# A change to a kernel

A Trainium2 kernel in raw Bass. Each change is traced through the code before it is run; then its result is given, and at the end why.

## The inputs

The reference program's inputs, by name, type and shape:

~~~text
L0_attn_a_x: float32 [8, 1024, 256]
L0_attn_a_in_proj_w: float32 [1024, 256]
L0_attn_a_in_proj_b: float32 [1024]
L0_attn_a_conv_w: float32 [512, 1, 4]
L0_attn_a_conv_b: float32 [512]
L0_attn_a_x_proj_w: float32 [32, 512]
L0_attn_a_x_proj_b: float32 [32]
L0_attn_a_dt_proj_w: float32 [512, 512]
L0_attn_a_dt_proj_b: float32 [512]
L0_attn_a_A_log: float32 [512, 16]
L0_attn_a_D_param: float32 [512]
L0_attn_a_out_proj_w: float32 [256, 512]
L0_attn_a_out_proj_b: float32 [256]
L0_attn_a_norm_alpha: float32 [256]
L0_attn_a_norm_bias: float32 [256]
L0_attn_a_in_norm_alpha: float32 [256]
L0_attn_a_in_norm_bias: float32 [256]
L0_attn_b_Wq: float32 [256, 256]
L0_attn_b_bq: float32 [256]
L0_attn_b_Wk: float32 [256, 256]
L0_attn_b_bk: float32 [256]
L0_attn_b_Wv: float32 [256, 256]
L0_attn_b_bv: float32 [256]
L0_attn_b_Wo: float32 [256, 256]
L0_attn_b_bo: float32 [256]
L0_ffn_router_w: float32 [16, 256]
L0_ffn_router_b: float32 [16]
L0_ffn_expert_w: float32 [16, 256, 256]
~~~

## The kernel

This version passes the check below. Parts that the changes do not touch are left out, as marked.

~~~python
import math
from contextlib import ExitStack
import concourse.bass as bass
from concourse import mybir
NB, L, D = 8, 1024, 256
E, N, TAPS = 512, 16, 4
P = 128
NT = L // P
NTILES = NB * NT
KD, EB = D // P, E // P
CH = 16
NC = P // CH
SL = CH + 1
ST = EB * N
HT = P // 2
HC = NC // 2
QT = P // 4
QC = NC // 4
RB = 32
X, TOPK = 16, 6
ROUTER = 15
DECAYS = (0, 6, 13, 19, 30, 37, 50, 64, 64)
AHEAD = 64
def build(nc, dram, out):
    f32, bf16 = mybir.dt.float32, mybir.dt.bfloat16
    ALU, ACT, AX = mybir.AluOpType, mybir.ActivationFunctionType, mybir.AxisListType
    ctx = ExitStack()
    with ctx:
        def sb(name, shape, dt=f32):
            return ctx.enter_context(nc.sbuf_tensor(name, shape, dt))
        def sig(name):
            return ctx.enter_context(nc.semaphore(name))
# ... lines 33 to 61 left out
        hb = [sb(f"hb{k}", [P, ST, SL]) for k in range(2)]
        prod = [sb(f"prod{k}", [P, N, EB, QT]) for k in range(2)]
        bbc = [sb(f"bbc{k}", [P, N, HT]) for k in range(2)]
        cbc = [sb(f"cbc{k}", [P, N, HT]) for k in range(2)]
# ... lines 66 to 89 left out
        sq = sb("sq", [P, ST])
# ... lines 91 to 108 left out
        AW = KD * L
        def half_major(h, n):
            return big[h][:, n * AW:(n + 1) * AW].rearrange("p (j l) -> p j l", j=KD)
# ... lines 112 to 116 left out
        ac = sb("ac", [P, 50])
        TG = 512
        NG = L // TG
        def rows_of(bufs, t):
            per = bufs[0].shape[1] * bufs[0].shape[2] // D
            return bufs[t // per][:].rearrange("p a b -> p (a b)")[:, (t % per) * D:(t % per + 1) * D]
        def x_rows(n):
            return rows_of((hb, sz + u)[n // NT % 2], n % NT)
        def x3_rows(n):
            return rows_of((bbc, cbc)[n // NT % 2], n % NT)
        F0, F1, YP, G0, G1 = (ctx.enter_context(nc.psum_tensor(f"ps{k}", [P, 512], f32)) for k in range(5))
        trio = ctx.enter_context(nc.psum_tensor("ps_dA", [P, 3 * 512], f32))
# ... lines 129 to 132 left out
        G = (G0, G1)
        GM, YT = (G0,), G1
        G4 = (G0, G1, F0, F1)
        XP = 512 - P
        QUAD = (BC, YP, F0, F1)
# ... lines 138 to 156 left out
        A = {n: sig("a_" + n) for n in dve_a + act_a + pe_a + sp_a}
        s_wa, s_wc = sig("s_wa"), sig("s_wc")
        M = {n: sig("m_" + n) for n in dve_m + act_m + pool_m + pe_m + sp_m}
        R = {n: sig("x_" + n) for n in dve_x + act_x + pe_x + sp_x}
        R["o"] = (R["o_even"], R["o_odd"])
        A["x"] = (A["x_even"], A["x_odd"])
        def head_start(eng, *groups):
            for d, names in groups:
                for n in names:
                    eng.sem_inc(d[n], AHEAD)
        def tile_of(t, b, r):
            return t[bass.ds(b, 1), bass.ds(r * P, P), :].rearrange("a p d -> p (a d)")
        def flat_tile(t, i):
            v = t.rearrange("b (t p) d -> (b t) p d", p=P)
            return v[bass.ds(i, 1), :, :].rearrange("a p d -> p (a d)")
        def pipeline(eng, step, first=4):
            edge = {-2: "LF", -1: "LFG", 0: "LFGS", 1: "LFGSB", 2: "LFGSBX", NTILES - 3: "FGSBXY",
                    NTILES - 2: "GSBXY", NTILES - 1: "SBXY", NTILES: "BXY", NTILES + 1: "XY", NTILES + 2: "Y"}
            for i in range(-2, first):
                step(i, i % 2, edge.get(i, "LFGSBXY"))
            with eng.Fori(first // 2, NTILES // 2 - 2) as j:
                for k in range(2):
                    step(j * 2 + k, k, "LFGSBXY")
            for i in range(NTILES - 4, NTILES + 2):
                step(i, i % 2, edge.get(i, "LFGSBXY"))
        def min_tiles(n, stages):
            return n if "G" in stages else NTILES
        def products_done(eng, i, c):
            eng.wait_ge(M["prodp"], AHEAD + i * NC + c + 1)
        def merged(slot):
            for b in range(NB + 1):
                for t in range(NT):
                    for p in range(X // 2):
                        slot(b, t, p)
        EARLY = 3
        LATE = (12, 15, 17, 19, 21, 22, 23, 30, 31, 32, 33, 34)
        HELD = len(LATE) - X // 2
        def late_pair(s):
            q = LATE.index(s)
            return (NTILES - 2, X // 2 - HELD + q) if q < HELD else (NTILES - 1, q - HELD)
        def in_time(i, p):
            return not (isinstance(i, int) and i == NTILES + 1 and p >= X // 2 - HELD)
        F2 = (F0, YP)
        def early_tile(i, c, back=0):
            if not isinstance(i, int) or i < NTILES:
                return None
            n = (i - NTILES - 1) * NC + c + EARLY - back
            return n if 0 <= n < NT else None
        def norm_bank(n):
            return (F2 if n < NT else (F0, F1))[n % 2]
        def routed(b, t):
            n = (b - 1) * NT + t + 1
            return n if 0 <= n < NTILES else None
        def flat(t):
            return t[:].rearrange("p a b -> p (a b)")
        def chunk_product(c):
            t0, tq = (c % HC) * CH, (c % QC) * CH
            return (prod[(c // QC) % 2][:].rearrange("p n e t -> p e n t")[:, :, :, tq:tq + CH],
                    hb[c % 2][:].rearrange("p (e n) s -> p e n s", e=EB)[:, :, :, 1:SL],
                    cbc[c // HC][:, :, t0:t0 + CH].rearrange("p (e n) s -> p e n s", e=1).broadcast_to([P, EB, N, CH]))
        block = ctx.enter_context(nc.Block())
        x2d, bcd = dram["x2d"], dram["bcd"]
        @block.sync
        def _(sp):
            for t, n in resident:
                sp.dma_start(t[:], dram[n]).then_inc(s_w, 16)
            head_start(sp, (M, sp_m), (R, sp_x), (A, sp_a))
            sp.wait_ge(M["xn"], AHEAD)
            sp.dma_start(xt[0][:], flat_tile(dram["x"], 0)).then_inc(M["x"], 16)
            sp.dma_start(w_in[:], dram["w_in"]).then_inc(s_win, 16)
            for t, n in heavy:
                sp.dma_start(t[:], dram[n]).then_inc(s_heavy, 16)
            for t, n in rows:
                sp.dma_start(t[:], dram[n]).then_inc(s_w2, 16)
            def passed():
                sp.sem_inc(s_passed, 1)
            def spread_rows(k, w, h):
                return bcd[k, h, w].partition_broadcast(P)
            def step(i, k, stages):
                if "S" in stages:
                    sp.wait_ge(M["bt"], AHEAD + i * NC)
                    sp.dma_start(bbc[1][:], spread_rows(k, 0, 1)).then_inc(M["bb1"], 16)
                if "B" in stages:
                    sp.wait_ge(M["x1"], AHEAD + i - 1)
                    sp.dma_start(xt[1][:], flat_tile(dram["x"], i - 1)).then_inc(M["xr"], 16)
                if "S" in stages:
                    products_done(sp, i - 1, NC - 1)
                    sp.dma_start(cbc[1][:], spread_rows(k, 1, 1)).then_inc(M["cc1"], 16)
                if "L" in stages:
                    sp.wait_ge(M["xn"], AHEAD + i + 3)
                    sp.dma_start(xt[0][:], flat_tile(dram["x"], i + 3)).then_inc(M["x"], 16)
                if "G" in stages:
                    sp.wait_ge(M["bcv"], AHEAD + i + 2)
                    sp.dma_start(bcd[1 - k].rearrange("h w n t -> (w n) h t"),
                                 bcv[:].rearrange("r (h t) -> r h t", h=2)).then_inc(M["bcd"], 16)
                    sp.wait_ge(M["bcd"], AHEAD + (i + 2) * 16)
                    passed()
                    sp.wait_ge(M["bt"], AHEAD + i * NC + HC)
                    sp.dma_start(bbc[0][:], spread_rows(1 - k, 0, 0)).then_inc(M["bb0"], 16)
                    products_done(sp, i, HC - 1)
                    sp.dma_start(cbc[0][:], spread_rows(1 - k, 1, 0)).then_inc(M["cc0"], 16)
                if isinstance(i, int) and i == NTILES:
                    first_batch()
                if "Y" in stages:
                    sp.wait_ge(R["ac"], AHEAD + (i - 2) * (X + 1))
                    sp.dma_start(flat_tile(x2d, i - 3), macc[1 - k][:]).then_inc(R["o"][1 - k], 16)
            def batch(b):
                for n in range(b * NT, (b + 1) * NT):
                    sp.dma_start(x_rows(n), flat_tile(x2d, n)).then_inc(A["x"][b % 2], 16)
            def first_batch():
                products_done(sp, NTILES - 1, NC - 1)
                for k in range(2):
                    sp.wait_ge(R["o"][k], AHEAD + NT // 2 * 16)
                batch(0)
                sp.wait_ge(M["y"], AHEAD + NTILES * 4)
                sp.dma_start(w_a, dram["w_qkvo"]).then_inc(s_wa, 16)
                sp.wait_ge(M["o4"], AHEAD + NTILES)
                sp.dma_start(bo_row[:], dram["bo_row"]).then_inc(s_wc, 16)
                sp.dma_start(hmask, dram["hmask"]).then_inc(s_wc, 16)
            pipeline(sp, step)
            step(NTILES + 2, 0, "Y")
            for k in range(2):
                sp.wait_ge(R["o"][k], AHEAD + NTILES // 2 * 16)
            for b in range(NB + 1):
                if b + 1 < NB:
                    sp.wait_ge(A["x3"], AHEAD + b * NT)
                    batch(b + 1)
                for n in range(max(b - 1, 0) * NT, b * NT):
                    sp.wait_ge(R["ac"], AHEAD + (n + NTILES + 1) * (X + 1))
                    sp.dma_start(flat_tile(out, n), macc[n % 2][:]).then_inc(R["o"][n % 2], 16)
            for k in range(2):
                sp.wait_ge(R["o"][k], AHEAD + NTILES * 16)
        @block.gpsimd
        def _(g):
            head_start(g, (M, pool_m))
            TT = nc.gpsimd.tensor_tensor
            def product(i, k, c):
                g.wait_ge(M["hs"], AHEAD + i * NC + c + 1)
                g.wait_ge(M["cc0" if c < HC else "cc1"], AHEAD + (i + 1) * 16)
                g.wait_ge(M["y"], AHEAD + i * 4 + c // QC - 1)
                dst, states, cc = chunk_product(c)
                TT(dst, states, cc, ALU.mult).then_inc(M["prodp"], 1)
            def inputs(i, k, c):
                g.wait_ge(M["u"], AHEAD + i + 1)
                g.wait_ge(M["bb0" if c < HC else "bb1"], AHEAD + (i + 1) * 16)
                products_done(g, i if c >= 2 else i - 1, (c - 2) % NC)
                t0, half = c * CH, c // HC
                TT(hb[c % 2][:].rearrange("p (e n) s -> p e n s", e=EB)[:, :, :, 1:SL],
                   u[k][:, :, t0:t0 + CH].rearrange("p e (n s) -> p e n s", n=1).broadcast_to([P, EB, N, CH]),
                   bbc[half][:, :, t0 - half * HT:t0 - half * HT + CH].rearrange("p (e n) s -> p e n s", e=1)
                   .broadcast_to([P, EB, N, CH]), ALU.mult).then_inc(M["bt"], 1)
            def extra(i, k, c, stages):
                if c == 1 and "G" in stages:
                    g.wait_ge(M["ldt"], AHEAD + i + 2)
                    g.wait_ge(M["xcv"], AHEAD + i + 2)
                    TT(u[1 - k][:], dt[:], xcv[1 - k][:], ALU.mult).then_inc(M["u"], 1)
                if c == 4 and "G" in stages:
                    g.wait_ge(M["ss"], AHEAD + i + 2)
                    g.wait_ge(M["yg"], AHEAD + (i if "B" in stages else 0))
                    TT(sz[1 - k][:], zt[:], sg[:], ALU.mult).then_inc(M["sz"], 1)
                if c == 5 and "F" in stages:
                    g.wait_ge(M["sx"], AHEAD + i + 3)
                    TT(xcv[k][:], xcv[k][:], sg[:], ALU.mult).then_inc(M["xcv"], 1)
                if c == 7 and "B" in stages:
                    g.wait_ge(M["o4"], AHEAD + i)
                    g.wait_ge(R["ac"], AHEAD + (i - 3) * (X + 1) + 1)
                    TT(x1b[1 - k][:], oo[:], xt[1][:], ALU.add).then_inc(M["x1"], 1)
            def step(i, k, stages):
                for c in range(NC):
                    if c == 0 and "B" in stages:
                        product(i - 1, 1 - k, NC - 1)
                    if c > 0 and "S" in stages:
                        product(i, k, c - 1)
                    if c < NC - 1 and "S" in stages:
                        inputs(i, k, c + 1)
                    extra(i, k, c, stages)
                if "G" in stages:
                    inputs(i + 1, 1 - k, 0)
            g.wait_ge(s_w, 16 * len(resident))
            pipeline(g, step)
        @block.scalar
        def _(a):
            act = nc.scalar.activation
            nc.scalar.preload_act_table_set("natural_log_exp_and_others")
            head_start(a, (M, act_m), (R, act_x), (A, act_a))
            a.wait_ge(s_w, 16 * len(resident))
            a.wait_ge(s_setup, 1)
            act(aneg[:], aneg[:], ACT.Exp).then_inc(s_aexp, 1)
            a.wait_ge(s_setup, 2)
            def decays(i, k, lo, hi):
                if lo == 0:
                    a.wait_ge(M["ldt"], AHEAD + i + 1)
                    a.wait_ge(M["dA"], AHEAD + (i - 1) * NC)
                for s in range(lo, hi):
                    last = act(zr[k][:, s, :], dt[:, s // N, :], ACT.Relu, bias=10.0, scale=aneg[:, s:s + 1])
                if hi == ST:
                    last.then_inc(M["zr"], 1)
            def exponentials(i, k, c):
                if c == 0:
                    a.wait_ge(M["zr"], AHEAD + i + 1)
                a.wait_ge(M["scan"], AHEAD + i * NC + c)
                act(dA3[:, :, 1:SL], zr[k][:, :, c * CH:(c + 1) * CH], ACT.Exp, bias=-10.0).then_inc(M["dA"], 1)
            def squares(i, c):
                q = i * NC + c
                a.wait_ge(M["scan"], AHEAD + q + 1)
                act(sq[:], hb[c % 2][:, :, CH:SL].rearrange("p a b -> p (a b)"), ACT.Square).then_inc(M["sq"], 1)
            def norms(i, c):
                q = i * NC + c
                a.wait_ge(M["nr"], AHEAD + q + 1)
                act(nrl[:], nrs[:], ACT.Ln, bias=1e-12).then_inc(M["nl"], 1)
                a.wait_ge(M["nl"], AHEAD + q + 1)
                a.wait_ge(M["hs"], AHEAD + q)
                act(nf, nrl[:], ACT.Exp, scale=-0.5, bias=math.log(10.0)).then_inc(M["ne"], 1)
            def copy_sums(i, half):
                a.wait_ge(M["y"], AHEAD + i * 4 + 2 * half + 2)
                a.wait_ge(M["yb"], AHEAD + (i - 1) * 2 + half + 1)
                act(yT[:, half * D:(half + 1) * D], YT[:, half * D:(half + 1) * D], ACT.Copy).then_inc(M["yt"], 1)
            def route_norm(n):
                a.wait_ge(R["mv"], AHEAD + n + 1)
                act(ms[:, 0:1], mmv[:, 1:2], ACT.Ln, bias=1e-5).then_inc(R["ln"], 1)
                a.wait_ge(R["ln"], AHEAD + n + 1)
                act(ms[:, 1:2], ms[:, 0:1], ACT.Exp, scale=-0.5).then_inc(R["rs"], 1)
                a.wait_ge(R["nmm"], AHEAD + n + 1)
                a.wait_ge(R["rs"], AHEAD + n + 1)
                act(ms[:, 14:15], ms[:, 13:14], ACT.Identity, scale=ms[:, 1:2]).then_inc(R["nmr"], 1)
            def route_norm2(n, x):
                a.wait_ge(R["nmr"], AHEAD + n + 1)
                a.wait_ge(R["xT"], AHEAD + n)
                act(mxn[:], x, ACT.Identity, bias=ms[:, 14:15], scale=ms[:, 1:2]).then_inc(R["xn"], 1)
            def route_copy(n, k, bank):
                a.wait_ge(R["xT"], AHEAD + n + 1)
                a.wait_ge(R["mm"], AHEAD + (n - 1) * 8)
                act(flat(mxT[k]), bank[:, 0:D], ACT.Copy).then_inc(R["xTs"], 1)
            def route_init(n, k, x, stored):
                a.wait_ge(R["router"], AHEAD + n * ROUTER + 11)
                stored()
                a.wait_ge(R["ac"], AHEAD + n * (X + 1))
                act(macc[k][:], x, ACT.Identity, bias=ms[:, 12:13]).then_inc(R["ac"], 1)
            def route_exp(n):
                a.wait_ge(R["nm"], AHEAD + n + 1)
                act(ex[:, 0:X], lgt[:], ACT.Exp, bias=ms[:, 2:3], accum_out=ms[:, 3:4]).then_inc(R["ex"], 1)
            table = ["ln"]
            def ln_exp():
                if table[0] != "ln":
                    nc.scalar.preload_act_table_set("natural_log_exp_and_others")
                table[0] = "ln"
            def sigmoid(o, x, **kw):
                table[0] = "sigmoid"
                return act(o, x, ACT.Sigmoid, **kw)
            def norm_scale(n):
                k = n % 2
                ln_exp()
                a.wait_ge(A["mv"], AHEAD + n + 1)
                act(sc[:, 2 * k:2 * k + 1], mv[:, k, 1:2], ACT.Ln, bias=1e-5).then_inc(A["ln"], 1)
                a.wait_ge(A["ln"], AHEAD + n + 1)
                act(sc[:, 2 * k + 1:2 * k + 2], sc[:, 2 * k:2 * k + 1], ACT.Exp, scale=-0.5).then_inc(A["rn"], 1)
            def norm_copy(n):
                t = n % NT
                a.wait_ge(A["xT"], AHEAD + n + 1)
                act(xTa[:, :, t * P:(t + 1) * P], norm_bank(n)[:, 0:D].rearrange("p (j l) -> p j l", j=KD),
                    ACT.Copy).then_inc(A["xTs"], 1)
            def step(i, k, stages):
                L_, F, G_, S_, B, X_ = (n in stages for n in "LFGSBX")
# ... lines 420 to 513 left out
            def group(m):
                return m // NG, slice(m % NG * TG, (m % NG + 1) * TG)
            def log_of(b, m, dst, mmd, done, c0):
                j, g = group(m)
                a.wait_ge(A["cv"], AHEAD + b + 1)
                a.wait_ge(A[mmd], AHEAD + b * 4 + m + 1)
                ln_exp()
                act(dst[:, j, g], QUAD[m][:], ACT.Ln, bias=ac[:, c0 + j:c0 + j + 1]).then_inc(A[done], 1)
            def reciprocal_of(b, m, dst, ready, done):
                j, g = group(m)
                a.wait_ge(A[ready], AHEAD + b * 4 + m + 1)
                ln_exp()
                act(dst[:, j, g], dst[:, j, g], ACT.Exp, scale=-1.0).then_inc(A[done], 1)
            def attend(b, s):
                if s < 12:
# ... lines 529 to 531 left out
                    if w < 2:
                        sigmoid(o, QUAD[s % 4][:], bias=bias, accum_out=ac[:, s:s + 1]).then_inc(A["pjs"], 1)
                    else:
                        act(o, QUAD[s % 4][:], ACT.Identity, bias=bias).then_inc(A["pjs"], 1)
# ... lines 536 to 547 left out
                if s == 31:
                    for j in range(KD):
                        a.wait_ge(A["nm"], AHEAD + b + 1)
                        ln_exp()
                        act(xTa[:, j, :], xTa[:, j, :], ACT.Exp, bias=ac[:, 42 + j:43 + j], accum_out=ac[:, 44 + j:45 + j])\
                            .then_inc(A["e"], 1)
                if s in (33, 34):
                    for m in (0, 1) if s == 33 else (2, 3):
                        j, g = group(m)
                        a.wait_ge(A["ci"], AHEAD + b * 4 + m + 1)
                        a.wait_ge(A["ks"], AHEAD + (b + 1) * 4)
                        sigmoid(r2[:, j, g], QUAD[m][:], bias=ac[:, 36 + j:37 + j]).then_inc(A["sa"], 1)
                if 36 <= s < 36 + NT:
                    t = s - 36
                    a.wait_ge(A["kvT"], AHEAD + b * NT + t + 1)
                    act(kv[:, t, :], QUAD[t % 4][:], ACT.Copy).then_inc(A["kvs"], 1)
                if b + 1 < NB and 49 <= s < 49 + NT:
                    norm_scale((b + 1) * NT + s - 49)
                if b + 1 < NB and 52 <= s < 52 + NT:
                    norm_copy((b + 1) * NT + s - 52)
            def slot(b, t, p):
                n, s = routed(b, t), t * (X // 2) + p
                if b < NB and s == 56:
                    attend(b, s)
                if n is not None:
# ... lines 573 to 579 left out
                    if p == 5:
                        ln_exp()
                        route_exp(r)
                if b < NB and s != 56:
                    attend(b, s)
                if b == 0 and t * (X // 2) + p == LATE[HELD - 1]:
                    route_init(NTILES - 1, 1, x1b[1][:], lambda: a.wait_ge(R["o"][1], AHEAD + (NTILES - 2) * 8))
                if n is not None and p == 7:
                    route_init(r, k, x, lambda: a.wait_ge(R["o"][k], AHEAD + (r - k) * 8))
            merged(slot)
        @block.tensor
        def _(pe):
            mm = nc.tensor.matmul
            head_start(pe, (M, pe_m), (R, pe_x), (A, pe_a))
            pe.wait_ge(s_w, 16 * len(resident))
            def sum_states(i, h):
                products_done(pe, i, (h + 1) * QC - 1)
                if h % 2 == 0:
                    pe.wait_ge(M["yt"], AHEAD + i * 2 + h // 2)
                for n in range(N):
                    last = mm(YT[:, h * P:(h + 1) * P], prod[h % 2][:, n, :, :].rearrange("p e t -> p (e t)"), ident[:],
                              start=(h % 2 == 0 and n == 0), stop=(h % 2 == 1 and n == N - 1), is_transpose=True)
                last.then_inc(M["y"], 1)
            def sums_back(i, half):
                pe.wait_ge(M["yt"], AHEAD + i * 2 + half + 1)
                for h in (2 * half, 2 * half + 1):
                    last = mm(YP[:, h * P:(h + 1) * P], yT[:, h * P:(h + 1) * P], ident[:], start=False, stop=(h == 3),
                              is_transpose=True)
                last.then_inc(M["yb"], 1)
            def route(n, k, bank):
                pe.wait_ge(R["xn"], AHEAD + n + 1)
                pe.wait_ge(R["lgb"], AHEAD + n)
                for j in range(KD):
                    last = nc.tensor.transpose(bank[:, j * P:(j + 1) * P], mxn[:, j * P:(j + 1) * P], ident[:])
                last.then_inc(R["xT"], 1)
            def logits(n, k, bank):
                pe.wait_ge(R["xTs"], AHEAD + n + 1)
                for j in range(KD):
                    last = mm(bank[:, D:D + X], mxT[k][:, j, :], w_r[:, j, :], start=(j == 0), stop=(j == KD - 1))
                last.then_inc(R["lg"], 1)
            def experts_mm(n, k, lo, hi, banks, fresh=False):
                for p in range(lo, hi):
                    r = p - len(banks) + (0 if p >= len(banks) else X // 2)
                    if fresh and p < len(banks):
                        pe.wait_ge(R["ac"], AHEAD + n * (X + 1))
                    else:
                        pe.wait_ge(R["ac"], AHEAD + n * (X + 1) + 2 * r + 3 - (0 if p >= len(banks) else X + 1))
                    for j in range(KD):
                        last = mm(banks[p % len(banks)][:], mxT[k][:, j, :], w_x[:, j, p * 512:(p + 1) * 512],
                                  start=(j == 0), stop=(j == KD - 1))
                    last.then_inc(R["mm"], 1)
            def skip(i, k):
                for e in range(EB):
                    mm(YP[:].rearrange("p (h e t) -> p e h t", h=4, e=EB)[:, e, :, :], ddp[:, e, :],
                       xcv[k][:, e, :].rearrange("p (h t) -> p h t", h=4), start=(e == 0), stop=False)
            def transposes(n):
                pe.wait_ge(A["xn"], AHEAD + n + 1)
                pe.wait_ge(A["xTs"], AHEAD + n - 1)
                for j in range(KD):
                    last = nc.tensor.transpose(norm_bank(n)[:, j * P:(j + 1) * P], xn[:, j * P:(j + 1) * P], ident[:])
                last.then_inc(A["xT"], 1)
            def step(i, k, stages):
                F, S_, B, X_, Y = (n in stages for n in "FSBXY")
                if isinstance(i, int) and i == 1:
                    pe.wait_ge(s_w2, 16 * len(rows))
                def pair(c):
                    if c < 7 and Y and in_time(i, c + 1):
                        experts_mm(i - 3, 1 - k, c + 1, c + 2, GM)
                    if c == 7 and X_ and not (isinstance(i, int) and i == NTILES + 1):
                        experts_mm(i - 2, k, 0, 1, GM)
                for c in range(NC):
                    if early_tile(i, c, 1) is not None:
# ... lines 652 to 663 left out
                    if c == 1:
                        if B:
                            sums_back(i - 1, 1)
                        if X_:
                            pe.wait_ge(M["bcv"], AHEAD + min_tiles(i + 2, stages))
                            route(i - 2, k, F1)
                        if isinstance(i, int) and i == -2:
# ... lines 671 to 735 left out
            def by_group(ms_, lhs, src, done, before):
                for m in ms_:
                    j, g = m // NG, m % NG
                    before(m)
                    mm(QUAD[m][:], lhs[j], src[:, j, g * TG:(g + 1) * TG], start=True, stop=True).then_inc(A[done], 1)
            def columns_of(first, done):
                for m in range(4):
                    last = mm(M1[:, m:m + 1], mats[:, first + m, :], c_eps6[:], start=True, stop=True)
                last.then_inc(A[done], 1)
            def attend(b, s):
# ... lines 746 to 798 left out
                    by_group((0, 1) if s == 47 else (2, 3), (mats[:, 8, :], mats[:, 9, :]), r1, "om", lambda m: None)
                if 51 <= s < 51 + NT:
                    t = s - 51
                    pe.wait_ge(A["og"], AHEAD + (b + 1) * 4)
                    pe.wait_ge(A["x2"], AHEAD + b * NT + max(t - 2, 0))
                    for j in range(KD):
                        last = mm((BC, YP, M1)[t % 3][:, 0:D], r2[:, j, t * P:(t + 1) * P], w_a[:, 3, j, :],
                                  start=(j == 0), stop=(j == KD - 1))
                    last.then_inc(A["om2"], 1)
                    if b + 1 < NB:
                        transposes((b + 1) * NT + t)
            def slot(b, t, p):
                n = (b - 1) * NT + t
                if b == 0 and t * (X // 2) + p in LATE:
                    m, q = late_pair(t * (X // 2) + p)
                    experts_mm(m, m % 2, q, q + 1, GM)
                if b > 0:
                    experts_mm(n + NTILES, n % 2, p, p + 1, G4 if b == NB else G, fresh=(b in (1, NB) and t == 0))
                m = routed(b, t)
                if m is not None:
                    if p == 2:
                        route(m + NTILES, m % 2, M0)
                    if p == 4:
                        logits(m + NTILES, m % 2, M0)
                if b < NB:
                    attend(b, t * (X // 2) + p)
            merged(slot)
        @block.vector
        def _(v):
            V = nc.vector
            TT, TS, STT = V.tensor_tensor, V.tensor_scalar, V.scalar_tensor_tensor
            head_start(v, (M, dve_m), (R, dve_x), (A, dve_a))
            V.memset(c_eps6[:], 1e-6)
# ... lines 832 to 836 left out
            def settle():
                v.sem_inc(s_settle, 1)
            def bias4(t):
                return t.rearrange("p (e t) -> p e t", t=1).broadcast_to([P, EB, P])
            def bank4(t):
                return t[:].rearrange("p (e t) -> p e t", e=EB)
            def scan(i, k, c):
                q = i * NC + c
                cur = hb[c % 2]
                v.wait_ge(M["dA"], AHEAD + q + 1)
                v.wait_ge(M["bt"], AHEAD + q + 1)
                v.wait_ge(M["st0"], AHEAD + q)
                states = cur[:].rearrange("p a b -> p (a b)")
                V.tensor_tensor_scan(states, dA, states, 0.0, ALU.mult,
                                     ALU.add).then_inc(M["scan"], 1)
            def reduce(i, c):
                q = i * NC + c
                v.wait_ge(M["sq"], AHEAD + q + 1)
                v.wait_ge(M["nl"], AHEAD + q)
                V.tensor_reduce(nrs[:], sq[:].rearrange("p (e n) -> p e n", e=EB), AX.X, ALU.add).then_inc(M["nr"], 1)
            def bound(i, c, top=1.0):
                q = i * NC + c
                cur, nxt = hb[c % 2], hb[(c + 1) % 2]
                v.wait_ge(M["ne"], AHEAD + q + 1)
                last = cur[:, :, CH:SL].rearrange("p (e n) s -> p e (n s)", e=EB)
                factor = nf.rearrange("p (e t) -> p e t", t=1).broadcast_to([P, EB, N])
                STT(nxt[:, :, 0:1].rearrange("p (e n) s -> p e (n s)", e=EB), factor, top, last, ALU.min, ALU.mult)\
                    .then_inc(M["st0"], 1)
                STT(last, factor, 1.0, last, ALU.min, ALU.mult).then_inc(M["hs"], 1)
            def route_norm1(n, x):
                V.bn_stats(mst[:], x).then_inc(R["st"], 1)
                v.wait_ge(R["st"], AHEAD + n + 1)
                settle()
                V.bn_aggr(mmv[:], mst[:]).then_inc(R["mv"], 1)
                v.wait_ge(R["mv"], AHEAD + n + 1)
                v.wait_ge(R["nmr"], AHEAD + n)
                TS(ms[:, 13:14], mmv[:, 0:1], -1.0, None, ALU.mult).then_inc(R["nmm"], 1)
            def route_logits(n, bank):
                v.wait_ge(R["lg"], AHEAD + n + 1)
                TT(lgt[:], bank[:, D:D + X], rb_row[:], ALU.add).then_inc(R["lgb"], 1)
            def route_scores(n):
                v.wait_ge(R["lgb"], AHEAD + n + 1)
                settle()
                V.max(mx8[:], lgt[:]).then_inc(R["router"], 1)
                v.wait_ge(R["router"], AHEAD + n * ROUTER + 1)
                TS(ms[:, 2:3], mx8[:, 0:1], -1.0, None, ALU.mult).then_inc(R["nm"], 1)
            def route_step(n, step):
                if step == 0:
                    v.wait_ge(R["ex"], AHEAD + n + 1)
                    V.reciprocal(ms[:, 4:5], ms[:, 3:4]).then_inc(R["router"], 1)
                elif step == 1:
                    settle()
                    V.max(t8[:], ex[:, 0:X]).then_inc(R["router"], 1)
                elif step == 2:
                    v.wait_ge(R["router"], AHEAD + n * ROUTER + 3)
                    V.memset(t8[:, TOPK:8], -1.0).then_inc(R["router"], 1)
                elif step == 3:
                    V.tensor_reduce(ms[:, 5:6], t8[:, 0:TOPK], AX.X, ALU.add).then_inc(R["router"], 1)
                elif step == 4:
                    v.wait_ge(R["router"], AHEAD + n * ROUTER + 4)
                    settle()
                    V.match_replace(rest[:], t8[:], ex[:], 0.0).then_inc(R["router"], 1)
                elif step == 5:
                    v.wait_ge(R["router"], AHEAD + n * ROUTER + 5)
                    TS(ms[:, 6:7], ms[:, 5:6], ms[:, 4:5], 1e-10, ALU.mult, ALU.add).then_inc(R["router"], 1)
                elif step == 6:
                    v.wait_ge(R["router"], AHEAD + n * ROUTER + 7)
                    V.reciprocal(ms[:, 7:8], ms[:, 6:7]).then_inc(R["router"], 1)
                elif step == 7:
                    v.wait_ge(R["router"], AHEAD + n * ROUTER + 8)
                    TS(ms[:, 8:9], ms[:, 5:6], ms[:, 4:5], ms[:, 7:8], ALU.mult, ALU.mult).then_inc(R["router"], 1)
                elif step == 8:
                    v.wait_ge(R["router"], AHEAD + n * ROUTER + 9)
                    TS(ms[:, 9:10], ms[:, 8:9], 1e-10, None, ALU.max).then_inc(R["router"], 1)
                    TS(ms[:, 12:13], ms[:, 8:9], 1e-10, None, ALU.mult).then_inc(R["router"], 1)
                elif step == 9:
                    v.wait_ge(R["router"], AHEAD + n * ROUTER + 10)
                    V.reciprocal(ms[:, 10:11], ms[:, 9:10]).then_inc(R["router"], 1)
                elif step == 10:
                    v.wait_ge(R["router"], AHEAD + n * ROUTER + 12)
                    TS(ms[:, 11:12], ms[:, 4:5], ms[:, 7:8], ms[:, 10:11], ALU.mult, ALU.mult).then_inc(R["router"], 1)
            def route_gate(n, k):
                v.wait_ge(R["router"], AHEAD + n * ROUTER + 6)
                TT(selp[:], ex[:, 0:X], rest[:, 0:X], ALU.subtract).then_inc(R["router"], 1)
                v.wait_ge(R["router"], AHEAD + n * ROUTER + 14)
                TS(gate[k][:], selp[:], ms[:, 11:12], None, ALU.mult).then_inc(R["router"], 1)
            def expert_sums(n, k, lo, hi, banks):
                if lo == 0:
                    v.wait_ge(R["router"], AHEAD + (n + 1) * ROUTER)
                for e in range(lo, hi):
                    v.wait_ge(R["mm"], AHEAD + n * 8 + e // 2 + 1)
                    v.wait_ge(R["ac"], AHEAD + n * (X + 1) + 1 + e)
                    STT(macc[k][:], banks[(e // 2) % len(banks)][:, (e % 2) * D:(e % 2 + 1) * D], gate[k][:, e:e + 1], macc[k][:],
                        ALU.mult, ALU.add).then_inc(R["ac"], 1)
            def columns(first, last):
                return ac[:, first:last]
            def sums(n):
                k = n % 2
                v.wait_ge(A["x"][n // NT % 2], AHEAD + (n // NT // 2 + 1) * NT * 16)
                V.bn_stats(st[:, k, :], x_rows(n)).then_inc(A["st"], 1)
            def moments(n):
                k = n % 2
                v.wait_ge(A["st"], AHEAD + n + 1)
                settle()
                V.bn_aggr(mv[:, k, :], st[:, k, :]).then_inc(A["mv"], 1)
            def norm(n):
                k = n % 2
                v.wait_ge(A["rn"], AHEAD + n + 1)
                v.wait_ge(A["xT"], AHEAD + n)
                TS(xn[:], x_rows(n), mv[:, k, 0:1], sc[:, 2 * k + 1:2 * k + 2], ALU.subtract, ALU.mult).then_inc(A["xn"], 1)
            def step(i, k, stages):
                L_, F, G_, S_, B, X_, Y = (n in stages for n in "LFGSBXY")
# ... lines 949 to 954 left out
                def expert(c):
                    if Y and in_time(i, c):
                        expert_sums(i - 3, 1 - k, 2 * c, 2 * c + 2, GM)
                def router(lo, hi):
                    if X_:
                        for s in range(lo, hi):
                            route_step(i - 2, s)
                def start(c):
                    if S_:
                        scan(i, k, c)
                    expert(c)
                    if early_tile(i, c) is not None:
                        sums(early_tile(i, c))
                        moments(early_tile(i, c))
                    if early_tile(i, c, 1) is not None:
                        norm(early_tile(i, c, 1))
                def halfway(c):
                    if S_:
                        reduce(i, c)
                def end(c):
                    if S_:
                        bound(i, c, 1.0 if c < NC - 1 or fresh is None else carry[:, bass.ds(fresh, 1)])
# ... lines 977 to 985 left out
                if B:
                    v.wait_ge(M["xr"], AHEAD + i * 16)
                    v.wait_ge(M["x1"], AHEAD + i - 1)
                    STT(oo[:], xt[1][:], r1b[1 - k][:], ob_row[:], ALU.mult, ALU.add).then_inc(M["o1"], 1)
                end(0)
                start(1)
# ... lines 992 to 1002 left out
                if B:
                    v.wait_ge(M["op"], AHEAD + i)
                    v.wait_ge(M["o1"], AHEAD + i)
                    TT(oo[:], oo[:], YP[:, 0:D], ALU.add).then_inc(M["o2"], 1)
                    v.wait_ge(M["o2"], AHEAD + i)
                    V.bn_stats(st[:, 2, :], oo[:]).then_inc(M["st3"], 1)
# ... lines 1009 to 1023 left out
                if F:
                    v.wait_ge(M["xi"], AHEAD + i + 3)
                    v.wait_ge(M["carry"], AHEAD + i + 3)
                    TT(xin[:, :, TAPS - 1:], bank4(F0), bias4(b_in[:, 0:EB]), ALU.add).then_inc(M["xib"], 1)
                if B:
                    v.wait_ge(M["se3"], AHEAD + i)
                    V.reciprocal(sc[:, 12:13], sc[:, 11:12]).then_inc(M["r3"], 1)
                    v.wait_ge(M["r3"], AHEAD + i)
                    STT(oo[:], oo[:], mv[:, 2, 0:1], ga_row[:], ALU.subtract, ALU.mult).then_inc(M["o3"], 1)
                if B:
                    v.wait_ge(M["o3"], AHEAD + i)
                    STT(oo[:], oo[:], sc[:, 12:13], be_row[:], ALU.mult, ALU.add).then_inc(M["o4"], 1)
                end(3)
                start(4)
# ... lines 1038 to 1110 left out
            def group(m):
                return m // NG, slice(m % NG * TG, (m % NG + 1) * TG)
            def head_masks(b, first, order, done):
                for m, c in enumerate(order):
                    TS(mats[:, first + m, :], hmask, columns(c, c + 1), None, ALU.mult).then_inc(A[done], 1)
            def weighted(b, ms_, src, dst, ready, done, c0):
                for m in ms_:
                    j, g = group(m)
                    v.wait_ge(A[ready], AHEAD + b * 4 + m + 1)
                    STT(dst[:, j, g], src[:, j, g], 1.0, dst[:, j, g], ALU.mult, ALU.mult,
                        accum_out=columns(c0 + m, c0 + m + 1)).then_inc(A[done], 1)
            def attend(b, s):
# ... lines 1123 to 1137 left out
                if s == 22:
                    v.wait_ge(A["qs"], AHEAD + (b + 1) * 4)
                    v.wait_ge(A["ks"], AHEAD + (b + 1) * 4)
                    V.tensor_reduce(columns(28, 32), columns(20, 28).rearrange("p (a g) -> p a g", g=NG), AX.X, ALU.add)\
                        .then_inc(A["s1"], 1)
                    v.wait_ge(A["s1"], AHEAD + b + 1)
                    TS(columns(32, 36), columns(28, 32), 1e-6, None, ALU.add).then_inc(A["s2"], 1)
                    v.wait_ge(A["s2"], AHEAD + b + 1)
# ... lines 1146 to 1149 left out
                if s in (25, 26):
                    for m in (0, 1) if s == 25 else (2, 3):
                        j, g = group(m)
                        v.wait_ge(A["cw"], AHEAD + b + 1)
                        v.wait_ge(A["co"], AHEAD + b * 4 + m + 1)
                        TS(xTa[:, j, g], QUAD[m][:], columns(38 + j, 39 + j), 1.0, ALU.add, ALU.min).then_inc(A["cs"], 1)
                if s == 27:
                    v.wait_ge(A["cs"], AHEAD + (b + 1) * 4)
                    TS(xTa, xTa, -1.0, None, ALU.max).then_inc(A["cc"], 1)
                if s in (28, 29):
                    j = s - 28
                    v.wait_ge(A["cc"], AHEAD + b + 1)
                    V.tensor_reduce(columns(40 + j, 41 + j), xTa[:, j, :], AX.X, ALU.max).then_inc(A["mx"], 1)
                if s == 29:
# ... lines 1164 to 1170 left out
                if s in (33, 34):
                    j = s - 33
                    v.wait_ge(A["rl"], AHEAD + b + 1)
                    STT(va[:, j, :], xTa[:, j, :], columns(48 + j, 49 + j), va[:, j, :], ALU.mult, ALU.mult).then_inc(A["v"], 1)
                if s == 46:
                    v.wait_ge(A["kv0"], AHEAD + b + 1)
                    for j in range(KD):
                        TT(mats[:, 8 + j, :], M1[:, j * P:(j + 1) * P], hmask, ALU.mult).then_inc(A["kvm"], 1)
                if s in (48, 49):
                    for m in (0, 1) if s == 48 else (2, 3):
                        j, g = group(m)
                        v.wait_ge(A["om"], AHEAD + b * 4 + m + 1)
                        TT(r2[:, j, g], QUAD[m][:], r2[:, j, g], ALU.mult).then_inc(A["og"], 1)
                if b + 1 < NB and 50 <= s < 50 + NT:
                    norm((b + 1) * NT + s - 50)
                if b + 1 < NB and 48 <= s < 48 + NT:
                    sums((b + 1) * NT + s - 48)
                    moments((b + 1) * NT + s - 48)
                if 52 <= s < 52 + NT:
                    t = s - 52
                    n = b * NT + t
                    v.wait_ge(A["om2"], AHEAD + n + 1)
                    TT(x3_rows(n), (BC, YP, M1)[t % 3][:, 0:D], bo_row[:], ALU.add).then_inc(A["x2"], 1)
                    v.wait_ge(A["x2"], AHEAD + n + 1)
                    TT(x3_rows(n), x3_rows(n), x_rows(n), ALU.add).then_inc(A["x3"], 1)
            def slot(b, t, p):
                n, r, s = (b - 1) * NT + t, routed(b, t), t * (X // 2) + p
                early = s in (20, 21, 22, 32, 33, 34, 46) or s >= 54
                if b < NB and early:
                    attend(b, s)
                if b == NB and r is not None and p == 0:
                    v.wait_ge(A["x3"], AHEAD + r + 1)
                    route_norm1(r + NTILES, x3_rows(r))
                if b == 0 and t * (X // 2) + p in LATE:
                    m, q = late_pair(t * (X // 2) + p)
                    expert_sums(m, m % 2, 2 * q, 2 * q + 2, GM)
                if b > 0:
                    expert_sums(n + NTILES, n % 2, 2 * p, 2 * p + 2, G4 if b == NB else G)
                if r is not None:
                    if p == 0 and b < NB:
                        v.wait_ge(A["x3"], AHEAD + r + 1)
                        route_norm1(r + NTILES, x3_rows(r))
                    if p == 5:
                        route_logits(r + NTILES, M0)
                        route_scores(r + NTILES)
                    if p >= 6:
                        for q in range(6 * (p - 6), min(6 * (p - 5), 11)):
                            route_step(r + NTILES, q)
                    if p == 7:
                        route_gate(r + NTILES, r % 2)
                if b < NB and not early:
                    attend(b, s)
            v.wait_ge(s_wc, 32)
            merged(slot)
def _param(a, blocks):
    import numpy as np
    return np.ascontiguousarray(a.reshape(blocks, P, -1).transpose(1, 0, 2))
def layout(i):
    import numpy as np
    g = {k.replace("L0_", ""): np.asarray(v) for k, v in i.items()}
    row = lambda a: np.ascontiguousarray(np.broadcast_to(a, (P, a.shape[0])))
    col = lambda a: np.ascontiguousarray(a.reshape(-1, P).T)
    hmask = np.kron(np.eye(P // 16), np.ones((16, 16))).astype(np.float32)
    xw = g["ffn_expert_w"]
    return {
        "x": g["attn_a_x"],
        "w_in": _param(g["attn_a_in_proj_w"].T, KD), "w_dt": _param(g["attn_a_dt_proj_w"].T, EB),
# ... lines 1238 to 1251 left out
def kernel(**inputs):
# ... lines 1253 to 1258 left out
    for name, a in layout(inputs).items():
        a = _np.ascontiguousarray(a)
        arrays[f"in_{name}"] = a
        dram[name] = nc.dram_tensor(f"in_{name}", a.shape, _mybir.dt.from_np(a.dtype), kind="ExternalInput").ap()
    for name in ("x2d",):
        dram[name] = nc.dram_tensor(name, (NB, L, D), _mybir.dt.float32, kind="Internal").ap()
    dram["bcd"] = nc.dram_tensor("bcd", (2, 2, 2, N, HT), _mybir.dt.float32, kind="Internal").ap()
    out = nc.dram_tensor("out_dram", (NB, L, D), _mybir.dt.float32, kind="ExternalOutput").ap()
# ... lines 1267 to 1270 left out
~~~

## The check

Each version is built for the chip and then run in the instruction-level simulator with its race detector on. The run must end, and the outputs must be finite and agree with the reference within bounds. A version can fail by a data race, a semaphore race, a deadlock, NaN or inf, wrong values, a read of memory that it has not written, or a refusal by the build. The simulator fills memory that was never written with NaN and refuses most reads of bytes that still belong to an earlier tile. The race detector takes semaphore waits and drains, with what follows from them, as order. Queue order serves between TensorE's matmuls and transposes, except in the row-tile case below; on another engine it does not order a compute instruction's write after an earlier compute instruction's read, whatever the distance. It also counts as data races, when nothing orders them, two engines on one PSUM bank and 32-partition quadrant, reads included; two matmuls from different row tiles of one tiling mode into one bank and quadrant; and two Pool instructions in which different Q7 cores both read or both write the same 16 partitions, the cores being counted from each operand's start partition. A wait on an engine's compute instruction covers its earlier compute instructions. Most reads of SBUF or PSUM bytes last written under another tensor's name are refused, padding included.

## Change 1, to the kernel above

~~~diff
--- before.py
+++ after.py
@@ -209,11 +209,13 @@
             return n if 0 <= n < NTILES else None
         def flat(t):
             return t[:].rearrange("p a b -> p (a b)")
-        def chunk_product(c):
-            t0, tq = (c % HC) * CH, (c % QC) * CH
-            return (prod[(c // QC) % 2][:].rearrange("p n e t -> p e n t")[:, :, :, tq:tq + CH],
-                    hb[c % 2][:].rearrange("p (e n) s -> p e n s", e=EB)[:, :, :, 1:SL],
-                    cbc[c // HC][:, :, t0:t0 + CH].rearrange("p (e n) s -> p e n s", e=1).broadcast_to([P, EB, N, CH]))
+        QUARTER_ENDS = (2, 4, 6, 7)
+        def states_product(c, s0, s1):
+            t0 = c * CH + s0 - 1
+            half, at, w = t0 // HT, t0 % HT, s1 - s0
+            return (prod[t0 // QT % 2][:].rearrange("p n e t -> p e n t")[:, :, :, t0 % QT:t0 % QT + w],
+                    hb[c % 2][:].rearrange("p (e n) s -> p e n s", e=EB)[:, :, :, s0:s1],
+                    cbc[half][:, :, at:at + w].rearrange("p (e n) s -> p e n s", e=1).broadcast_to([P, EB, N, w]))
         block = ctx.enter_context(nc.Block())
         x2d, bcd = dram["x2d"], dram["bcd"]
         @block.sync
@@ -253,7 +255,7 @@
                     passed()
                     sp.wait_ge(M["bt"], AHEAD + i * NC + HC)
                     sp.dma_start(bbc[0][:], spread_rows(1 - k, 0, 0)).then_inc(M["bb0"], 16)
-                    products_done(sp, i, HC - 1)
+                    products_done(sp, i, HC)
                     sp.dma_start(cbc[0][:], spread_rows(1 - k, 1, 0)).then_inc(M["cc0"], 16)
                 if isinstance(i, int) and i == NTILES:
                     first_batch()
@@ -290,12 +292,27 @@
         def _(g):
             head_start(g, (M, pool_m))
             TT = nc.gpsimd.tensor_tensor
+            def multiply(c, s0, s1):
+                dst, states, cc = states_product(c, s0, s1)
+                return TT(dst, states, cc, ALU.mult)
             def product(i, k, c):
-                g.wait_ge(M["hs"], AHEAD + i * NC + c + 1)
-                g.wait_ge(M["cc0" if c < HC else "cc1"], AHEAD + (i + 1) * 16)
+                g.wait_ge(M["scan"], AHEAD + i * NC + c + 1)
                 g.wait_ge(M["y"], AHEAD + i * 4 + c // QC - 1)
-                dst, states, cc = chunk_product(c)
-                TT(dst, states, cc, ALU.mult).then_inc(M["prodp"], 1)
+                if c == 0:
+                    g.wait_ge(M["cc0"], AHEAD + (i + 1) * 16)
+                    multiply(c, 1, CH).then_inc(M["prodp"], 1)
+                elif c % QC == 0:
+                    multiply(c, 0, 1)
+                    if c == HC:
+                        g.wait_ge(M["cc1"], AHEAD + (i + 1) * 16)
+                    multiply(c, 1, CH).then_inc(M["prodp"], 1)
+                elif c < NC - 1:
+                    multiply(c, 0, CH).then_inc(M["prodp"], 1)
+                else:
+                    multiply(c, 0, CH)
+            def last_product(i):
+                g.wait_ge(M["hs"], AHEAD + i + 1)
+                multiply(NC - 1, CH, SL).then_inc(M["prodp"], 1)
             def inputs(i, k, c):
                 g.wait_ge(M["u"], AHEAD + i + 1)
                 g.wait_ge(M["bb0" if c < HC else "bb1"], AHEAD + (i + 1) * 16)
@@ -323,15 +340,18 @@
                     TT(x1b[1 - k][:], oo[:], xt[1][:], ALU.add).then_inc(M["x1"], 1)
             def step(i, k, stages):
                 for c in range(NC):
-                    if c == 0 and "B" in stages:
-                        product(i - 1, 1 - k, NC - 1)
-                    if c > 0 and "S" in stages:
-                        product(i, k, c - 1)
-                    if c < NC - 1 and "S" in stages:
-                        inputs(i, k, c + 1)
-                    extra(i, k, c, stages)
-                if "G" in stages:
-                    inputs(i + 1, 1 - k, 0)
+                    if "S" in stages:
+                        product(i, k, c)
+                    if c == NC - 1:
+                        extra(i, k, c, stages)
+                    if c == NC - 1 and "S" in stages:
+                        last_product(i)
+                    if c < NC - 2 and "S" in stages:
+                        inputs(i, k, c + 2)
+                    if c >= NC - 2 and "G" in stages:
+                        inputs(i + 1, 1 - k, c + 2 - NC)
+                    if c < NC - 1:
+                        extra(i, k, c, stages)
             g.wait_ge(s_w, 16 * len(resident))
             pipeline(g, step)
         @block.scalar
@@ -365,7 +385,9 @@
                 a.wait_ge(M["nr"], AHEAD + q + 1)
                 act(nrl[:], nrs[:], ACT.Ln, bias=1e-12).then_inc(M["nl"], 1)
                 a.wait_ge(M["nl"], AHEAD + q + 1)
-                a.wait_ge(M["hs"], AHEAD + q)
+                a.wait_ge(M["st0"], AHEAD + q)
+                if c == 0:
+                    a.wait_ge(M["hs"], AHEAD + i)
                 act(nf, nrl[:], ACT.Exp, scale=-0.5, bias=math.log(10.0)).then_inc(M["ne"], 1)
             def copy_sums(i, half):
                 a.wait_ge(M["y"], AHEAD + i * 4 + 2 * half + 2)
@@ -593,7 +615,7 @@
             head_start(pe, (M, pe_m), (R, pe_x), (A, pe_a))
             pe.wait_ge(s_w, 16 * len(resident))
             def sum_states(i, h):
-                products_done(pe, i, (h + 1) * QC - 1)
+                products_done(pe, i, QUARTER_ENDS[h])
                 if h % 2 == 0:
                     pe.wait_ge(M["yt"], AHEAD + i * 2 + h // 2)
                 for n in range(N):
@@ -811,9 +833,12 @@
                 n = (b - 1) * NT + t
                 if b == 0 and t * (X // 2) + p in LATE:
                     m, q = late_pair(t * (X // 2) + p)
-                    experts_mm(m, m % 2, q, q + 1, GM)
+                    if t * (X // 2) + p == LATE[0]:
+                        pe.wait_ge(R["ac"], AHEAD + m * (X + 1) + 2 * q + 1)
+                        pe.wait_ge(M["yt"], AHEAD + NTILES * 2)
+                    experts_mm(m, m % 2, q, q + 1, G)
                 if b > 0:
-                    experts_mm(n + NTILES, n % 2, p, p + 1, G4 if b == NB else G, fresh=(b in (1, NB) and t == 0))
+                    experts_mm(n + NTILES, n % 2, p, p + 1, G4 if b == NB else G, fresh=(b == NB and t == 0))
                 m = routed(b, t)
                 if m is not None:
                     if p == 2:
@@ -858,11 +883,13 @@
                 q = i * NC + c
                 cur, nxt = hb[c % 2], hb[(c + 1) % 2]
                 v.wait_ge(M["ne"], AHEAD + q + 1)
+                products_done(v, i, c - 1)
                 last = cur[:, :, CH:SL].rearrange("p (e n) s -> p e (n s)", e=EB)
                 factor = nf.rearrange("p (e t) -> p e t", t=1).broadcast_to([P, EB, N])
                 STT(nxt[:, :, 0:1].rearrange("p (e n) s -> p e (n s)", e=EB), factor, top, last, ALU.min, ALU.mult)\
                     .then_inc(M["st0"], 1)
-                STT(last, factor, 1.0, last, ALU.min, ALU.mult).then_inc(M["hs"], 1)
+                if c == NC - 1:
+                    STT(last, factor, 1.0, last, ALU.min, ALU.mult).then_inc(M["hs"], 1)
             def route_norm1(n, x):
                 V.bn_stats(mst[:], x).then_inc(R["st"], 1)
                 v.wait_ge(R["st"], AHEAD + n + 1)
@@ -1203,7 +1230,7 @@
                     route_norm1(r + NTILES, x3_rows(r))
                 if b == 0 and t * (X // 2) + p in LATE:
                     m, q = late_pair(t * (X // 2) + p)
-                    expert_sums(m, m % 2, 2 * q, 2 * q + 2, GM)
+                    expert_sums(m, m % 2, 2 * q, 2 * q + 2, G)
                 if b > 0:
                     expert_sums(n + NTILES, n % 2, 2 * p, 2 * p + 2, G4 if b == NB else G)
                 if r is not None:
~~~

### Trace

1. Hunks, in the diff's order.
- `chunk_product` becomes `states_product(c, s0, s1)`. It takes columns s0 to s1 of `hb[c % 2]` and maps column s to time c*16 + s - 1 in `prod` and `cbc`. `QUARTER_ENDS` is new.
- sync: the reload of `cbc[0]` waits on `products_done(sp, i, HC)`.
- gpsimd: `product` waits on `scan` instead of `hs`, `last_product` is new, and `step` issues `inputs` for c + 2.
- scalar: `norms` waits on `st0`, and on `hs` only at c = 0.
- tensor: `sum_states` uses `QUARTER_ENDS`. The LATE experts use banks `G`, with two extra waits, and `fresh` is narrower.
- vector: `bound` waits on `prodp` and writes the scaled last column only at c = 7. LATE sums use `G`.

2. Index map. c = 0 covers columns 1..15, times 0..14. c = 1 covers columns 0..15: t0 = 15, `prod[0]` 15:31. c = 2 first does column 0: t0 = 31, `prod[0]` slot 31; then columns 1..15: t0 = 32, `prod[1]` 0:15. c = 4 does column 0 at t0 = 63 (`cbc[0]` index 63), then t0 = 64 on `cbc[1]`. c = 7 does t0 = 111, `prod[1]` 15:31, and `last_product` does t0 = 127, slot 31. All 128 times are written once and no slice crosses a buffer.

3. Does column 0 hold the right state when it is read? `bound(c)` writes `nxt[:, :, 0:1]` as min(factor, 1) times the last column, the value formerly put back in the last column. `scan(c+1)` runs over all 17 columns in place. Whether column 0 survives depends on column 0 of `dA`, which is set in lines left out. The scan's chaining across rows already needs a reset there. The tile's last state uses `top` in `st0` but 1.0 in `hs`, which is why c = 7 keeps its own STT.

4. Counts. `prodp` rises once for each of c = 0..6, nothing for the plain c = 7, and once in `last_product`: 8 per tile, so `products_done(i, c)` keeps its base. Quarter 0 ends with product 2, quarter 1 with 4, quarter 2 with 6, quarter 3 with `last_product` at count 8: `(2, 4, 6, 7)` agrees. `hs` now counts one per tile: `last_product` waits for i + 1, and `norms` at c = 0 waits for i. Both fit.

5. `cbc[0]` is read by product 4's column 0, so `products_done(sp, i, HC)`, count i*8 + 5, covers it. Product 4 waits for `cc1` of tile i, which sync issues in the S part of the same step, before that wait. No cycle there.

6. Column 0 reuse: `bound(c)` writes column 0 of `hb[(c+1)%2]`, last read by product c - 1 (for c = 1 by `scan(0)`, since product 0 starts at column 1). `products_done(v, i, c - 1)` closes that; for c = 0 it asks for i*8, which includes the previous tile's `last_product`.

7. Columns 1..16 reuse, the removed `hs` wait. Formerly `product(c)` waited for `hs` count c + 1, an increment after `bound(c)`, which itself followed `squares(c)` through `sq`, `nr`, `ne`. `inputs(c + 2)`, waiting for `products_done(..., c)`, thereby followed every reader of column 16 of `hb[c % 2]`. Now `product(c)` waits `M["scan"]` >= AHEAD + i*8 + c + 1 in place of `hs`. Does any other wait restore the order?

8. Tile 0, c = 0, by hand. Pool: `product(0)` waits scan >= 65, y >= 63, cc0 >= 80, then reads `hb[0]` columns 1..15 and raises `prodp` to 65. Next comes `inputs(0, 0, 2)`: u >= 65, bb0 >= 80, prodp >= 65. It then writes `hb[0][..., 1:SL]`, columns 1..16.
- ACT: `squares(0, 0)` waits scan >= 65 and reads `hb[0][:, :, CH:SL]`, column 16.
- DVE: `bound(0, 0)` waits ne >= 65 and prodp >= 64, then reads `last = cur[:, :, CH:SL]`, column 16.
Column 16 lies inside the Pool write.

9. Possible covers. The scan wait covers DVE work up to scan(0); `squares(0)` and `bound(0)` come after it. The `u`, `bb0` and `cc0` waits concern per-tile inputs from before the chunk. y >= 63 is met by the head start. `extra(i, k, 0)` has no branch for c = 0, and it is issued after `inputs` anyway. The overview in the Trainium skill states that the engines run in parallel and synchronise only through semaphores, so nothing holds the Pool write behind the ACT or DVE read.

10. A middle trip, c = 3: `inputs(i, k, 5)` follows `product(3)`, hence scan(3), hence `st0` from `bound(2)`. It needs `bound(3)`, one step later. The shortage is always one chunk. For c = 6, `inputs(i+1, 1-k, 0)` is likewise ahead of `bound(6)`. For c = 7, `last_product` waits `hs`, so `inputs(i+1, 1-k, 1)` is ordered. Seven of eight chunks are exposed.

11. Consequence beyond the detector: `bound(0)` waits through Square, reduce, Ln and Exp, while Pool has one product ahead of its overwrite. Column 16 may hold raw inputs of chunk 2 when it is read, giving finite wrong carries. The unordered pair itself is present on every schedule.

12. Remaining places. `nf`: `st0` >= q covers the first STT of the previous chunk, and `hs` >= i covers the second at tile ends. LATE on `G0`/`G1`: G1 is `YT`, and `M["yt"]` >= AHEAD + 64*2 closes its last transposes' copy. The first LATE trip waits `ac` at 2q + 1 sums; later trips use the two-bank wait in `experts_mm`. The gpsimd operands stay in SBUF, with 3-free-dim patterns as before. Lines of `step` and `attend` are left out and not needed here.

13. Weighing: the indices, counts and quarter ends hold. The write of `inputs(c + 2)` over column 16 against the reads in `squares(c)` and `bound(c)` is unordered from the first tile on. Wrong values could follow from it, but the race is certain and met first. The forecast is a data race in `hb[0]`, Pool write against ACT and DVE reads.

Verdict before the run: it fails with a data race (chance of passing: 4 in 100).

### Result

The version failed with a data race.

~~~text
RaceCondition: Single-core race (core 0)
WRITE(hb0) without proper synchronization with prior op READ(hb0) which is DVE instruction #83, but this WRITE is only synchronized with DVE instructions through #80.
Prior Instruction I-12389 : DVE TensorScalarPtr wait:S[m_prodp]>=64 out=[dt.float32@hb1_set:[[1088, 128], [17, 64]]] in=[dt.float32@ps_dA_set+1104:[[1536, 128], [1, 4], [0, 16]], 1, dt.float32@hb0_set+16:[[1088, 128], [17, 64]]] op0=AluOpType.min reverse0=False op1=AluOpType.mult reverse1=False apply_transpose=False is_tensor_scalar_addr=False is_scalar_tensor_tensor=True is_tensor_tensor_scan=False negate_second_output=False  update:S[m_st0]++1
Current Instruction I-604 :  PL TensorTensor wait:S[m_prodp]>=65 out=[dt.float32@hb0_set+1:[[1088, 128], [17, 64], [1, 16]]] in=[dt.float32@u0_set+32:[[512, 128], [128, 4], [0, 16], [1, 16]], dt.float32@bbc0_set+32:[[1024, 128], [0, 4], [64, 16], [1, 16]]] op=AluOpType.mult  update:S[m_bt]++1
~~~

## Trying a fix

Steps 7, 8 and 10 found it: I-604 is `inputs(0, 0, 2)`, waiting only `m_prodp` 65; I-12389 is the `st0` STT of `bound(0, 0)`, DVE #83, while Pool knows #80. `inputs` must wait for `st0` of chunk c - 2, with `extra` kept free of that wait.

~~~diff
--- before.py
+++ after.py
@@ -317,4 +317,5 @@
                 g.wait_ge(M["u"], AHEAD + i + 1)
                 g.wait_ge(M["bb0" if c < HC else "bb1"], AHEAD + (i + 1) * 16)
+                g.wait_ge(M["st0"], AHEAD + i * NC + c - 1)
                 products_done(g, i if c >= 2 else i - 1, (c - 2) % NC)
                 t0, half = c * CH, c // HC
@@ -343,6 +344,5 @@
                     if "S" in stages:
                         product(i, k, c)
-                    if c == NC - 1:
-                        extra(i, k, c, stages)
+                    extra(i, k, c, stages)
                     if c == NC - 1 and "S" in stages:
                         last_product(i)
@@ -351,6 +351,4 @@
                     if c >= NC - 2 and "G" in stages:
                         inputs(i + 1, 1 - k, c + 2 - NC)
-                    if c < NC - 1:
-                        extra(i, k, c, stages)
             g.wait_ge(s_w, 16 * len(resident))
             pipeline(g, step)
~~~

`st0` at i*8 + c - 1 means `bound` of chunk c - 2 has read column 16 (at chunk 7 its second STT, which raises `hs`, reads it again and is covered by `last_product`'s `hs` wait), and its `ne` wait brings `squares` with it. `bound(c)` needs only product c - 1, issued earlier on Pool, so no cycle shows. `extra(c)` now precedes the new wait and again follows inputs only up to c + 1, as in the kernel. Left-out ACT, PE and DVE orders, and faults hidden by this early race, remain the risk; a pass is more likely than not. Chance of passing: 66 in 100.

The patched version passed the check.

The pass confirms that `st0` closes the pair, and the patch cures the fault. It gives up the overlap of `inputs(c + 2)` with `bound(c)` and with the Square, reduce, Ln and Exp that `bound(c)` follows, and it moves `extra`. The moved `extra` was not tested alone. Not "only" `m_prodp`: I-604 follows waits on `u` and `bb0` too. "As in the kernel" fails at c = 7, where `inputs(i + 1, 1 - k, 0)` now precedes `extra`. Product c - 1 is also not all that `bound(c)` needs from Pool: it follows `scan(c)`, whose `bt` wait needs `inputs(i, k, c)`, which Pool also issues earlier. That no cycle runs through the left-out ACT, PE and DVE lines rests on the run having ended, not on printed code. The patched version was not run on a chip.

## Why change 1 failed

Before the change, `product(c)` waited on `hs`, raised by the last instruction of `bound(c)`, and that chain protected column 16. The deciding rule is in the check and in the overview of the Trainium skill: engines run in parallel, and only semaphores order them. A chip could be harmed: Pool has one product to finish while `bound(0)` waits through four operations, so the carry can come from chunk 2's inputs.

The trace in hindsight. Steps 7 and 8 decided it: the removed `hs` wait, then the tile 0 trip. Step 12 is false in "waits `ac` at 2q + 1 sums": the first of a tile's `ac` increments is `route_init`'s, so with q = 4 at `LATE[0]` the wait asks for the init and 8 sums. The patched version keeps the rest of the change except the place of `extra`, so the simulator's pass bears out the index map, the quarter ends and the move to banks `G`. Step 3 left open the reset of `dA` column 0, on left-out lines; that pass is consistent with one being there. The ACT half of the finding in step 13 is not named by the message and stays likely.

To carry over. When a consumer's wait is moved to an earlier signal of the same producer, list every later read or write that the old wait covered transitively, and check that the next access that conflicts with each is still ordered after it, directly or through other waits.
